# A change to a kernel

A Trainium2 kernel in raw Bass. Each change is traced through the code before it is run; then its result is given, and at the end why.

## The inputs

From the reference program:

~~~python
kernel_name = 'mk_prb_d1_jaxref_r8_5cb91b'
~~~

The reference program's inputs, by name, type and shape:

~~~text
L0_attn_x: float32 [16, 256, 128]
L0_attn_Wq: float32 [128, 128]
L0_attn_bq: float32 [128]
L0_attn_Wk: float32 [128, 128]
L0_attn_bk: float32 [128]
L0_attn_Wv: float32 [128, 128]
L0_attn_bv: float32 [128]
L0_attn_Wo: float32 [128, 128]
L0_attn_bo: float32 [128]
L0_attn_rel_k: float32 [257, 8]
L0_attn_rel_v: float32 [257, 8]
L0_ffn_W1: float32 [512, 128]
L0_ffn_b1: float32 [512]
L0_ffn_W2: float32 [128, 512]
L0_ffn_b2: float32 [128]
~~~

## The kernel

This version passes the check below. Parts that the changes do not touch are left out, as marked.

~~~python
import math
from contextlib import ExitStack
import numpy as np
import concourse.bass as bass
from concourse import mybir
F32 = mybir.dt.float32
F16 = mybir.dt.float16
BF16 = mybir.dt.bfloat16
U32 = mybir.dt.uint32
ALU = mybir.AluOpType
ACT = mybir.ActivationFunctionType
X_AXIS = mybir.AxisListType.X
B, S, D = 16, 256, 128
H = 16
HD = D // H
M = 128
NREL = 2 * M + 1
FF = 4 * D
P = 128
TOK = B * S
KH = S // P
FT = FF // P
G, HH = 4, 4
PARTS = 3
KR = PARTS * 32
QN = 32
NQB = S // QN
J, Q0 = 4, 8
BG = B // 8
UNITS = B
COLS = H * QN
CH = 4
NCH = TOK // (CH * P)
VD = HH * HD
VC = 2 * VD + 1
RC = 2 * HD + 1
QH = QN // 2
LO = COLS // 2
REL_PARTS = (4, 4, 4, 4, 5, 5, 6)
EW = 2 * S - 1 - 24
ESTART = EW - S
EWIN = S + Q0 - 1
PAD = S - 1 - M
NU = 2 * S - P
LN_EPS = 1e-5
Q_EPS = 1e-5
SCALE = 1.0 / math.sqrt(HD)
def wait(eng, sem, value):
    if isinstance(value, int) and value <= 0:
        return
    eng.wait_ge(sem, value)
def layer_kernel(nc, x, wqT, bq, wkT, bk, wvT, bv, woT, bo, rel_kT, rel_v, w1T, b1, w2T, b2, out):
    ctx = ExitStack()
    with ctx:
        def sb(name, shape, dt):
            return ctx.enter_context(nc.sbuf_tensor(name, shape, dt))
        def sem(name):
            return ctx.enter_context(nc.semaphore(name))
        q_dram = nc.dram_tensor("q_dram", (2, D, TOK), F16, kind="Internal").ap()
        relv_dram = nc.dram_tensor("relv_dram", (2 * S, HD), F32, kind="Internal").ap()
        y_dram = nc.dram_tensor("y_dram", (P, TOK // P, D), F32, kind="Internal").ap()
        identf = sb("identf", [P, P], F32)
        identb = sb("identb", [P, P], BF16)
        negid = sb("negid", [P, P], BF16)
        sel = sb("sel", [P, QN], F16)
        hmask = sb("hmask", [P, HH], F32)
        kst = sb("kst", [KR, G, TOK], F16)
        e4 = sb("e4", [KR, EW], F16)
        qbd = sb("qbd", [KR, 2, G, HH, J * 8 * Q0], F16)
        qrel = sb("qrel", [KR, H, J, 8 * Q0], F16)
        qrel_by_q = sb("qrel_by_q", [KR, 4, Q0, H * J, 2], F16)
        v_sb = sb("v_sb", [P, TOK // P, G, VC], F16)
        gv = sb("gv", [P, NU, RC], F16)
        ewin = sb("ewin", [KR, EWIN], F16)
        gwin = sb("gwin", [P, KH, QN, RC], F16)
        attT = sb("attT", [P, B, S], F32)
        xr = sb("xr", [P, BG, S, HD], F32)
# ... lines 78 to 95 left out
        q_hi, q_lo = carve([TOK], F16), carve([TOK], F16)
# ... lines 97 to 116 left out
        bcol = sb("bcol", [P, 2 + FT], F32)
# ... lines 118 to 137 left out
        ps_s = ctx.enter_context(nc.psum_tensor("ps_s", [P, 2, KH, COLS], F32))
        ps_t = ctx.enter_context(nc.psum_tensor("ps_t", [P, 512], F32))
        ps_o = ctx.enter_context(nc.psum_tensor("ps_o", [P, 512], F32))
        ps_r = ctx.enter_context(nc.psum_tensor("ps_r", [P, 512], F32))
        ps_y = ctx.enter_context(nc.psum_tensor("ps_y", [P, 512], F32))
        q_out = [sem(f"q_out{i}") for i in range(BG)]
        q_in = [sem(f"q_in{i}") for i in range(BG)]
        qrel_in, by_q_ready = sem("qrel_in"), sem("by_q_ready")
        kst_in, kst_last, y_out = sem("kst_in"), sem("kst_last"), sem("y_out")
        build_first(nc, locals())
        build_main(nc, locals())
def query_source(v, s, bg):
    return v["q_dram"].rearrange("s (h d) (a n c) -> s a h d n c", d=HD, a=BG, n=NQB)[1 if s == 2 else 0, bg]
def load_rel_queries(eng, v, qb, bg):
    for s in range(PARTS):
        src = query_source(v, s, bg)
        for k in range(4):
            rows = slice(32 * s + HD * k, 32 * s + HD * k + HD)
            own = src.rearrange("h d n c -> d h n c")[:, :, bass.ds(qb, 1), 64 * k:64 * k + 64][:, :, 0, :]
            eng.dma_start(v["qrel"][rows, :, k, :], own).then_inc(v["qrel_in"], 16)
def load_queries(eng, v, qb, bg):
    for s in range(PARTS):
        src = query_source(v, s, bg)
        for k in range(4):
            rows = slice(32 * s + HD * k, 32 * s + HD * k + HD)
            own = src.rearrange("(g k) d n c -> k d g n c", k=HH)[k, :, :, bass.ds(qb, 1), :][:, :, 0, :]
            eng.dma_start(v["qbd"][rows, bg, :, k, :], own).then_inc(v["q_in"][bg], 16)
def stack_keys(eng, v, i, signal):
    cols = bass.ds(i * (2 * CH * P), 2 * CH * P)
    for g in range(G):
        for s, part in enumerate(("k_hi", "k_lo", "k_hi")):
            eng.dma_start(v["kst"][32 * s:32 * s + 32, g, cols], v[part][32 * g:32 * g + 32, cols]).then_inc(signal, 16)
def save_rest(eng, v, i):
    own = bass.ds(i * (2 * CH), 2 * CH)
    eng.dma_start(v["y_dram"][:, own, :], v["x_sb"][:, own, :]).then_inc(v["y_out"], 16)
def build_first(nc, v):
    x, out = v["x"], v["out"]
    q_dram, relv_dram, y_dram = v["q_dram"], v["relv_dram"], v["y_dram"]
    w16, hf, xT16, bhl, pick = v["w16"], v["hf"], v["xT16"], v["bhl"], v["pick"]
    x_sb, xn, xT, hid = v["x_sb"], v["xn"], v["xT"], v["hid"]
    q_hi, q_lo, k_hi, k_lo = v["q_hi"], v["q_lo"], v["k_hi"], v["k_lo"]
    kst, e4, v_sb, gv, gvraw, eraw = v["kst"], v["e4"], v["v_sb"], v["gv"], v["gvraw"], v["eraw"]
    wqkv, bvb, bobb, bo2b, onesf, bcol = v["wqkv"], v["bvb"], v["bobb"], v["bo2b"], v["onesf"], v["bcol"]
    wthr, wneg = v["wthr"], v["wneg"]
# ... lines 182 to 184 left out
    ps_s, ps_t, ps_o, ps_r, ps_y = v["ps_s"], v["ps_t"], v["ps_o"], v["ps_r"], v["ps_y"]
    ps_f = ps_s[:, 1, 1, :]
    ctx = ExitStack()
    with ctx:
        def sem(name):
            return ctx.enter_context(nc.semaphore(name))
# ... lines 191 to 193 left out
        ones_ready, ident_ready, zero_ready = sem("ones_ready"), sem("ident_ready"), sem("zero_ready")
        dve_step, tab_ready, zero_q = sem("dve_step"), sem("tab_ready"), sem("zero_q")
        wabs_ready, gamma_ready, wq_ready = sem("wabs_ready"), sem("gamma_ready"), sem("wq_ready")
        var_ready, rstd_ready, xn_ready = sem("var_ready"), sem("rstd_ready"), sem("xn_ready")
        xnT_ready, xT_ready = sem("xnT_ready"), sem("xT_ready")
        q_ready, k_ready, v_ready = sem("q_ready"), sem("k_ready"), sem("v_ready")
        qhi_ready, khi_ready, qlo_ready, klo_ready = sem("qhi_ready"), sem("khi_ready"), sem("qlo_ready"), sem("klo_ready")
        v_copied, h_ready, hid_used, f_ready, y_ready = sem("v_copied"), sem("h_ready"), sem("hid_used"), sem("f_ready"), sem("y_ready")
        hhi_ready, hlo_ready, xhi_ready, xlo_ready = sem("hhi_ready"), sem("hlo_ready"), sem("xhi_ready"), sem("xlo_ready")
        bias_ready = sem("bias_ready")
        q_out, kst_in, y_out = v["q_out"], v["kst_in"], v["y_out"]
        block = ctx.enter_context(nc.Block())
        x_t = x.rearrange("b (h p) d -> p (b h) d", p=P)
        def loop(eng, body):
            for i in range(NCH // 2):
                body(i, i == NCH // 2 - 1)
        def tiles(i, p, n=CH):
            return bass.ds(i * (2 * n) + p * n, n)
        def by_pair(t):
            return t.rearrange("p (m x q y) -> p m x q y", m=NQB * J, x=B // 2, y=2)
        def save_queries(eng, bg):
            eng.wait_ge(qlo_ready, NCH // 2 * (bg + 1))
            for s, src in enumerate((q_hi, q_lo)):
                eng.dma_start(q_dram[s].rearrange("p (a m c) -> a p m c", a=BG, m=NQB * J)[bg],
                              src.rearrange("p (m a c) -> p m a c", a=BG, m=NQB * J)[:, :, bg, :]).then_inc(q_out[bg], 16)
        @block.sync
        def _(sp):
            half = TOK // P // 2
            sp.dma_start(x_sb[:, 0:CH, :], x_t[:, 0:CH, :]).then_inc(x_in[0], 16)
            sp.dma_start(x_sb[:, CH:2 * CH, :], x_t[:, CH:2 * CH, :]).then_inc(x_in[1], 16)
            sp.dma_start(wqkv[:, 0, :], v["wqT"]).then_inc(w_in, 16)
            sp.dma_start(wqkv[:, 1, :], v["wkT"]).then_inc(w_in, 16)
            sp.dma_start(wqkv[:, 2, :], v["wvT"]).then_inc(w_in, 16)
            sp.dma_start(bcol[:, 0:1], v["bq"].rearrange("(p o) -> p o", o=1)).then_inc(w_in, 16)
            sp.dma_start(bcol[:, 1:2], v["bk"].rearrange("(p o) -> p o", o=1)).then_inc(w_in, 16)
            with nc.allow_non_contiguous_dma(reason="512 bias values"):
                sp.dma_start(bcol[:, 2:2 + FT], v["b1"].rearrange("(t p) -> p t", p=P)).then_inc(w_in, 16)
            for t, src in ((bvb, "bv"), (bobb, "bo"), (bo2b, "b2")):
                sp.dma_start(t, v[src].rearrange("(o d) -> o d", o=1).to_broadcast([P, D])).then_inc(w_in, 16)
            sp.dma_start(x_sb[:, 2 * CH:half, :], x_t[:, 2 * CH:half, :]).then_inc(x_in[2], 16)
            sp.dma_start(x_sb[:, half:, :], x_t[:, half:, :]).then_inc(x_in[3], 16)
            sp.dma_start(relv_dram[0:PAD, :], v["rel_v"][0:1, :].to_broadcast([PAD, HD])).then_inc(relv_out, 16)
            sp.dma_start(relv_dram[PAD:PAD + NREL, :], v["rel_v"][:, :]).then_inc(relv_out, 16)
            sp.dma_start(relv_dram[PAD + NREL:2 * S, :],
                         v["rel_v"][NREL - 1:NREL, :].to_broadcast([2 * S - PAD - NREL, HD])).then_inc(relv_out, 16)
            sp.wait_ge(relv_out, 48)
            win = bass.AP(tensor=relv_dram.tensor, offset=0, ap=[[HD, P], [1, NU * HD]])
            sp.dma_start(gvraw.rearrange("p u d -> p (u d)"), win).then_inc(gv_in, 16)
            sp.wait_ge(pads_ready, 2)
            for s in range(PARTS):
                for j in range(J):
                    r0, c0 = 32 * s + HD * j, PAD - 24 + 8 * j
                    sp.dma_start(eraw[r0:r0 + HD, c0:c0 + NREL], v["rel_kT"]).then_inc(e_in, 16)
            for half, (i0, i1) in enumerate(((0, NCH // 4), (NCH // 4, NCH // 2 - 1))):
                for i in range(i0, i1):
                    sp.wait_ge(klo_ready, 2 * i + 2)
                    stack_keys(sp, v, i, kst_in)
                    sp.wait_ge(y_ready, 2 * i + 2)
                    save_rest(sp, v, i)
                if half == 0:
                    save_queries(sp, 0)
            sp.wait_ge(q_out[0], 32)
            sp.wait_ge(zero_q, 2)
            load_rel_queries(sp, v, 0, 0)
            load_queries(sp, v, 0, 0)
            save_queries(sp, 1)
        @block.scalar
        def _(act):
            act.dma_start(w1_sb[:, 0, :], v["w1T"]).then_inc(ff_in, 16)
            act.dma_start(w1_sb[:, 1, :].rearrange("p (t n) -> p t n", t=FT),
                          v["w2T"].rearrange("(t p) n -> p t n", p=P)).then_inc(ff_in, 16)
            with nc.allow_non_contiguous_dma(reason="end rows of rel_k"):
                for end in range(2):
                    src = bass.AP(tensor=v["rel_kT"].tensor, offset=end * (NREL - 1), ap=[[0, KR // HD], [NREL, HD], [1, 1]])
                    act.dma_start(rcol[:, end:end + 1], src).then_inc(pad_in, 16)
            def copy_xT(c, p):
                act.wait_ge(xnT_ready, c + 1)
                wait(act, v_ready, c - 1)
                nc.scalar.activation(xT[:, p, :], ps_t[:, :], ACT.Copy).then_inc(xT_ready, 1)
                nc.scalar.activation(xT16[:, p, 0, :], ps_t[:, :], ACT.Copy).then_inc(xhi_ready, 1)
            def hidden(c, f):
                act.wait_ge(h_ready, c * FT + f + 1)
                wait(act, hlo_ready, c * FT + f - 1)
                nc.scalar.activation(hf[:, f % 2, :], ps_s[:, 0, f % 2, :], ACT.Relu, bias=bcol[:, 2 + f:3 + f])
                wait(act, hid_used, (c - 1) * FT + f + 1)
                nc.scalar.activation(hid[:, 0, f, :], ps_s[:, 0, f % 2, :], ACT.Relu,
                                     bias=bcol[:, 2 + f:3 + f]).then_inc(hhi_ready, 1)
            copy_xT(0, 0)
            act.wait_ge(w_in, 144)
            def body(i, last):
                for p in range(2):
                    c = 2 * i + p
                    act.wait_ge(q_ready, c + 1)
                    for b in range(2):
                        dst = by_pair(q_hi)[:, :, bass.ds(2 * i + p, 1), :, b]
                        ins = nc.scalar.activation(dst[:, :, 0, :], ps_o[:, S * b:S * b + S].rearrange("p (m q) -> p m q", q=Q0),
                                                   ACT.Identity, bias=bcol[:, 0:1])
                    ins.then_inc(qhi_ready, 1)
                    if not (last and p == 1):
                        copy_xT(c + 1, 1 - p)
                    hidden(c, 0)
                    hidden(c, 1)
                    act.wait_ge(k_ready, c + 1)
                    nc.scalar.activation(k_hi[:, tiles(i, p, CH * P)], ps_r[:, :], ACT.Identity,
                                         bias=bcol[:, 1:2]).then_inc(khi_ready, 1)
                    hidden(c, 2)
                    hidden(c, 3)
            loop(act, body)
        @block.gpsimd
        def _(pool):
            nc.gpsimd.memset(identf[:, :], 0.0).then_inc(zero_ready, 1)
            nc.gpsimd.memset(onesf, 1.0).then_inc(ones_ready, 1)
            nc.gpsimd.memset(neghalf[:, :], -0.5).then_inc(ones_ready, 1)
            pool.wait_ge(zero_ready, 1)
            nc.gpsimd.affine_select(out=identf[:, :], in_=identf[:, :], compare_op=ALU.not_equal, fill=1.0, base=0,
                                    pattern=[[-1, P]], channel_multiplier=1).then_inc(ident_ready, 1)
            pool.wait_ge(ones_ready, 2)
            def inverse_deviation(c, p):
                pool.wait_ge(var_ready, c + 1)
                nc.gpsimd.tensor_tensor(rstd[:, p, :], vare[:, p, :], neghalf[:, :], ALU.pow).then_inc(rstd_ready, 1)
            def hidden_low(c, f):
                pool.wait_ge(hhi_ready, c * FT + f + 1)
                nc.gpsimd.tensor_tensor(hid[:, 1, f, :], hf[:, f % 2, :], hid[:, 0, f, :], ALU.subtract).then_inc(hlo_ready, 1)
            inverse_deviation(0, 0)
            inverse_deviation(1, 1)
            nc.gpsimd.memset(v["qbd"][:, :, :, :, :].rearrange("p s g h c -> p (s g h c)").bitcast(F32), 0.0).then_inc(zero_q, 1)
            def body(i, last):
                for p in range(2):
                    if not last:
                        inverse_deviation(2 * i + p + 2, p)
                    for f in range(FT):
                        hidden_low(2 * i + p, f)
                    if isinstance(i, int) and i + p == 0:
                        nc.gpsimd.memset(v["qrel"][:, :, :, :].rearrange("p h j c -> p (h j c)").bitcast(F32), 0.0).then_inc(zero_q, 1)
            loop(pool, body)
        @block.vector
        def _(dve):
# ... lines 331 to 388 left out
            mid = PAD + M
            nc.vector.tensor_copy(eraw[:, 0:mid], rcol[:, 0:1].to_broadcast([KR, mid])).then_inc(pads_ready, 1)
            nc.vector.tensor_copy(eraw[:, mid:], rcol[:, 1:2].to_broadcast([KR, EW - mid])).then_inc(pads_ready, 1)
            start = done[0]
            def body(i, last):
                done[0] = start + i * 6
                for p in range(2):
                    c = 2 * i + p
                    dve.wait_ge(qhi_ready, c + 1)
                    for b in range(2):
                        lo, hi = (by_pair(t)[:, :, bass.ds(2 * i + p, 1), :, b][:, :, 0, :]
                                  for t in (q_lo, q_hi))
                        ins = nc.vector.scalar_tensor_tensor(
                            out=lo, in0=ps_o[:, S * b:S * b + S].rearrange("p (m q) -> p m q", q=Q0),
                            scalar=bcol[:, 0:1], in1=hi, op0=ALU.add, op1=ALU.subtract)
                    ins.then_inc(qlo_ready, 1)
                    if not last:
                        statistics(i + 1, p, c + 2)
                    if not (last and p == 1):
                        dve.wait_ge(xhi_ready, c + 2)
                        nc.vector.tensor_tensor(xT16[:, 1 - p, 1, :], ps_t[:, :], xT16[:, 1 - p, 0, :],
                                                ALU.subtract).then_inc(xlo_ready, 1)
                    if not (isinstance(i, int) and c == 0):
                        add_hidden(c - 1, bass.ds(i * (2 * CH) + (p * CH - CH), CH))
                    dve.wait_ge(khi_ready, c + 1)
                    nc.vector.scalar_tensor_tensor(
                        out=k_lo[:, tiles(i, p, CH * P)], in0=ps_r[:, :], scalar=bcol[:, 1:2],
                        in1=k_hi[:, tiles(i, p, CH * P)], op0=ALU.add, op1=ALU.subtract).then_inc(klo_ready, 1)
                    if not last:
                        normalize(i + 1, p, c + 2)
                    dve.wait_ge(v_ready, c + 1)
                    v4 = ps_y[:, :].rearrange("p (t g e) -> p t g e", t=CH, g=G)
                    v_hi = v_sb[:, tiles(i, p), :, 0:VD]
                    nc.vector.tensor_copy(v_hi, v4).then_inc(v_copied, 1)
                    dve.wait_ge(v_copied, 2 * c + 1)
                    nc.vector.tensor_tensor(v_sb[:, tiles(i, p), :, VD + 1:VC], v4, v_hi,
                                            ALU.subtract).then_inc(v_copied, 1)
                    if isinstance(i, int) and i == 0 and p == 1:
                        dve.wait_ge(e_in, 16 * PARTS * J)
                        nc.vector.tensor_copy(e4[:, :], eraw[:, :]).then_inc(tab_ready, 1)
                        dve.wait_ge(tab_ready, 1)
                        nc.vector.tensor_tensor(e4[32:64, :], eraw[32:64, :], e4[32:64, :], ALU.subtract)
                        rel_v_table(0)
                    if last:
                        rel_v_table(1 + p)
            def add_hidden(c, own):
                dve.wait_ge(f_ready, c + 1)
                nc.vector.tensor_tensor(x_sb[:, own, :], ps_f.rearrange("p (t n) -> p t n", t=CH),
                                        x_sb[:, own, :], ALU.add).then_inc(y_ready, 1)
            def rel_v_table(third):
                dve.wait_ge(gv_in, 16)
                own = slice(NU // 3 * third, NU // 3 * third + NU // 3)
                nc.vector.tensor_copy(gv[:, own, 0:HD], gvraw[:, own, :]).then_inc(tab_ready, 1)
                dve.wait_ge(tab_ready, 2 + third)
                nc.vector.tensor_tensor(gv[:, own, HD + 1:RC], gvraw[:, own, :], gv[:, own, 0:HD], ALU.subtract)
# ... lines 444 to 461 left out
        def _(pe):
            def transpose(c, p):
                pe.wait_ge(xn_ready, c + 1)
                wait(pe, xlo_ready, c)
                for t in range(CH):
                    ins = nc.tensor.transpose(ps_t[:, P * t:P * t + P], xn[:, p, t, :], identf[:, :])
                ins.then_inc(xnT_ready, 1)
# ... lines 469 to 471 left out
            pe.wait_ge(ones_ready, 2)
            nc.tensor.matmul(ps_f[:, 0:2], onesf, wabs[:, :], start=True, stop=True).then_inc(gamma_ready, 1)
            pe.wait_ge(w_in, 144)
            def up(c, p, f):
                wait(pe, hhi_ready, c * FT + f - 1)
                for x in range(2):
                    ins = nc.tensor.matmul(ps_s[:, 0, f % 2, :], w16[:, 0, P * f:P * f + P], xT16[:, p, x, :],
                                           start=(x == 0), stop=(x == 1))
                ins.then_inc(h_ready, 1)
            def down(c):
                wait(pe, y_ready, c)
                for f in range(FT):
                    pe.wait_ge(hlo_ready, c * FT + f + 1)
                    for t in range(CH):
                        for x in range(2):
                            ins = nc.tensor.matmul(ps_f[:, P * t:P * t + P], hid[:, x, f, P * t:P * t + P],
                                                   w16[:, 1, P * f:P * f + P], start=(f == 0 and x == 0 and t == 0),
                                                   stop=False, skip_group_check=True)
                    ins.then_inc(hid_used, 1)
                add_bias(ps_f, 0).then_inc(f_ready, 1)
            def add_bias(bank, which):
                return nc.tensor.matmul(bank.rearrange("p (t n) -> p t n", t=CH), pick[0:64, :],
                                        bhl[0:64, which, :].rearrange("p (o n) -> p o n", o=1).to_broadcast([64, CH, D]),
                                        start=False, stop=True, skip_group_check=True)
            def body(i, last):
                for p in range(2):
                    c = 2 * i + p
                    pe.wait_ge(xT_ready, c + 1)
                    wait(pe, qlo_ready, c)
                    nc.tensor.matmul(ps_o[:, :], wqkv[:, 0, :], xT[:, p, :], start=True, stop=True).then_inc(q_ready, 1)
                    if not (last and p == 1):
                        transpose(c + 1, 1 - p)
                    if isinstance(i, int) and c == 0:
                        pe.wait_ge(wq_ready, 1)
                    pe.wait_ge(xlo_ready, c + 1)
                    up(c, p, 0)
                    up(c, p, 1)
                    if not (isinstance(i, int) and c == 0):
                        down(c - 1)
                    wait(pe, klo_ready, c)
                    nc.tensor.matmul(ps_r[:, :], wqkv[:, 1, :], xT[:, p, :], start=True, stop=True).then_inc(k_ready, 1)
                    up(c, p, 2)
                    up(c, p, 3)
                    wait(pe, v_copied, 2 * c)
                    if isinstance(i, int) and c == 0:
                        pe.wait_ge(bias_ready, 1)
                    for t in range(CH):
                        nc.tensor.matmul(ps_y[:, P * t:P * t + P], xT[:, p, P * t:P * t + P], wqkv[:, 2, :],
                                         start=(t == 0), stop=False, skip_group_check=True)
                    add_bias(ps_y[:, :], 1).then_inc(v_ready, 1)
            loop(pe, body)
            down(NCH - 1)
def build_main(nc, v):
    q_dram, q_out = v["q_dram"], v["q_out"]
    kst, e4, qbd, qrel, qrel_by_q, v_sb, gv, probs = v["kst"], v["e4"], v["qbd"], v["qrel"], v["qrel_by_q"], v["v_sb"], v["gv"], v["probs"]
    s0, p32, rsum = v["s0"], v["p32"], v["rsum"]
    attT, xr, mx, mcol = v["attT"], v["xr"], v["mx"], v["mcol"]
    obd2, gwin, ewin = v["obd2"], v["gwin"], v["ewin"]
    rden, rmask, obd, rrden, hmask, sel = v["rden"], v["rmask"], v["obd"], v["rrden"], v["hmask"], v["sel"]
    identb, negid = v["identb"], v["negid"]
    ps_s, ps_o, ps_r, ps_y = v["ps_s"], v["ps_o"], v["ps_r"], v["ps_y"]
    ps_tb = v["ps_t"][:, 0:COLS // 2].bitcast(BF16).rearrange("p (g n) -> p g n", g=G)
    o_ps = ps_o[:, 0:G * (VD + 1)].rearrange("p (g e) -> p g e", g=G)
    r_ps = ps_r[:, 0:QH * RC].rearrange("p (q e) -> p q e", e=RC)
    y_ps = ps_y[:, 0:8 * QN].rearrange("p (b q) -> p b q", b=8)
    NDMA = PARTS * 4
    qrel_words = qrel[:, :, :, :].rearrange("p h j c -> p (h j c)").bitcast(U32)
    by_q_words = qrel_by_q[:, :, :, :, :].rearrange("p x q m y -> p (x q m y)").bitcast(U32)
    BY_Q = ((), (), (), (0,), (1,), (2,), (), (3,))
    y_dram, out, identf, ps_t = v["y_dram"], v["out"], v["identf"], v["ps_t"]
    OUT_PARTS = [(bg, qh) for qh in range(KH) for bg in range(BG)]
    NT = TOK // P
    y_sb = v["big"][:, 0:NT * D].rearrange("p (t n) -> p t n", n=D)
    y_v, y_src = (t.rearrange("p (b h) d -> p h b d", h=KH) for t in (y_sb, y_dram))
# ... lines 546 to 551 left out
    ALL = NQB * UNITS
    ctx = ExitStack()
    with ctx:
        def sem(name):
            return ctx.enter_context(nc.semaphore(name))
# ... lines 557 to 563 left out
        rsum_ready, gwin_ready, ewin_ready = sem("rsum_ready"), sem("gwin_ready"), sem("ewin_ready")
# ... lines 565 to 571 left out
        block = ctx.enter_context(nc.Block())
        def loop(eng, body):
            for qb in range(NQB):
                body(qb, qb == NQB - 1)
# ... lines 576 to 584 left out
        def _(pool):
            def half_pair(x, half):
                src, dst = pair_words(x, Q0 // 2 * half, Q0 // 2)
                nc.gpsimd.tensor_copy(dst, src).then_inc(by_q_ready, 1)
            def body(qb, last):
                for k in range(UNITS):
                    n = UNITS * qb + k
                    for x in BY_Q[k % 8] if not (last and k >= 8) else ():
                        su = qb * BG + k // 8 + 1
                        pool.wait_ge(qrel_in, (su + 1) * (16 * NDMA))
                        pool.wait_ge(scores_ready, 8 * (su - 1) + 2 * x + 2)
                        pool.wait_ge(maxT_ready, n + 1)
                        half_pair(x, 0)
                        pool.wait_ge(half_copied, n + 2)
                        pool.wait_ge(scores_ready, n + 2)
                        half_pair(x, 1)
            loop(pool, body)
        @block.sync
        def _(sp):
            save_rest(sp, v, NCH // 2 - 1)
            stack_keys(sp, v, NCH // 2 - 1, v["kst_last"])
            def body(qb, last):
                for bg in range(BG):
                    su = qb * BG + bg
                    if isinstance(qb, int) and qb == 0:
                        if bg == 0:
                            continue
                        sp.wait_ge(q_out[bg], 32)
                    sp.wait_ge(by_q_ready, 8 * su)
                    load_rel_queries(sp, v, qb, bg)
                    wait(sp, scores_ready, 8 * (su - 1))
                    load_queries(sp, v, qb, bg)
            loop(sp, body)
            sp.wait_ge(max_ready, ALL)
            sp.dma_start(wo_sb, v["woT"]).then_inc(wo_in, 16)
            sp.wait_ge(rel_ready, 4 * NQB - 2)
            for m, (bg, qh) in enumerate(OUT_PARTS):
                sp.dma_start(y_v[:, qh, 8 * bg:8 * bg + 8, :], y_src[:, qh, 8 * bg:8 * bg + 8, :]).then_inc(y_in[m], 16)
            for m, (bg, qh) in enumerate(OUT_PARTS):
                sp.wait_ge(y_sum_ready, 2 * (m + 1))
                sp.dma_start(out_t[qh, :, 8 * bg:8 * bg + 8, :], y_v[:, qh, 8 * bg:8 * bg + 8, :]).then_inc(y_sum_out, 16)
            sp.wait_ge(y_sum_out, 16 * len(OUT_PARTS))
        @block.tensor
        def _(pe):
            def scores(qb, k):
# ... lines 630 to 633 left out
                if k == 0:
                    pe.wait_ge(ewin_ready, qb + 1)
                if isinstance(qb, int) and qb == 0 and S * k == (NCH - 2) * CH * P:
                    pe.wait_ge(v["kst_last"], 16 * PARTS * G)
                for kh in range(KH):
                    wait(pe, (exp0_ready, exp_ready)[kh], UNITS * qb + k - 1)
                    bank = ps_s[:, k % 2, kh, :]
                    for g in range(G):
                        rhs = qbd[:, k // 8, g, :, :].rearrange("p h (j x q y) -> p (h j) x q y", j=J, x=4, y=2)[:, :, k % 8 // 2, :, k % 2]
                        nc.tensor.matmul(bank[:, P * g:P * g + P], kst[:, g, S * k + P * kh:S * k + P * kh + P], rhs,
                                         start=(g == 0), stop=False, skip_group_check=True)
                    for q in range(Q0):
                        rhs = qrel_by_q[:, k % 8 // 2, q, :, k % 2]
                        lhsT = ewin[:, P * kh + Q0 - 1 - q:P * kh + Q0 - 1 - q + P]
                        ins = nc.tensor.matmul(bank.rearrange("p (m q) -> p m q", q=Q0)[:, :, q], lhsT, rhs,
                                               start=False, stop=(q == Q0 - 1), skip_group_check=True)
                    ins.then_inc((half_ready, scores_ready)[kh], 1)
            def pv(qb, k):
                n = UNITS * qb + k
                pe.wait_ge(hi_ready, n + 1)
                pe.wait_ge(lo_ready, KH * (n + 1))
                wait(pe, obd_ready, n)
                for g in range(G):
                    for kh in range(KH):
# ... lines 658 to 666 left out
            def transposed(qb, k):
                pe.wait_ge(obd_lo_ready, UNITS * qb + k + 1)
                if k % 8 == 0:
                    wait(pe, oT_copied, BG * qb + k // 8)
                for x in range(2):
                    ins = nc.tensor.matmul(y_ps[:, k % 8, :], obd2[:, k % 2, x, :, :, :].rearrange("p g h d -> p (g h d)"), sel[:, :],
                                           start=(x == 0), stop=(x == 1))
                ins.then_inc(oT_ready, 1)
            def relative(qb, bg, part):
                first, last = sum(REL_PARTS[:part]), sum(REL_PARTS[:part + 1])
                if first % QH == 0:
                    wait(pe, rsum_ready, 2 * (BG * qb + bg) + first // QH)
                if bg == 0:
                    pe.wait_ge(gwin_ready, QN // 8 * qb + (last - 1) // 8 + 1)
                for q in range(first, last):
                    for kh in range(KH):
# ... lines 683 to 727 left out
            def body(qb, last):
                for k in range(UNITS):
                    n = UNITS * qb + k
                    pe.wait_ge(max_ready, n + 1)
                    wait(pe, mcol_ready, n)
                    for g in range(G):
                        ins = nc.tensor.transpose(ps_tb[:, g, :], mx[:, P * g:P * g + P], identb[:, :])
                    ins.then_inc(maxT_ready, 1)
                    if k < UNITS - 1:
                        scores(qb, k + 1)
                    elif not last:
                        scores(qb + 1, 0)
                    if unit(qb, k - 3):
                        pv(*unit(qb, k - 3))
                    pe.wait_ge(mcol_ready, n + 1)
                    for kh in range(KH):
                        for g in range(G):
                            ins = nc.tensor.matmul(ps_s[:, k % 2, kh, P * g:P * g + P],
                                                   mcol[:, k % 2, g:g + 1].to_broadcast([P, P]), negid[:, :],
                                                   start=False, stop=(g == G - 1), skip_group_check=True)
                        ins.then_inc((shifted0, shifted)[kh], 1)
                    if unit(qb, k - 5):
                        transposed(*unit(qb, k - 5))
                    relative_step(qb, k)
# ... lines 752 to 779 left out
        def _(act):
# ... lines 781 to 784 left out
            def copy_half(qb, k):
                n = UNITS * qb + k
                act.wait_ge(half_ready, n + 1)
                wait(act, max_ready, n)
                nc.scalar.activation(s0[:, :], ps_s[:, k % 2, 0, :], ACT.Copy).then_inc(half_copied, 1)
# ... lines 790 to 796 left out
            def high_part(qb, k, kh):
                n = UNITS * qb + k
                if kh == 0:
# ... lines 800 to 802 left out
                    if isinstance(qb, int) and qb == 0 and k == 0:
                        act.wait_ge(q_out[1], 32)
                        act.wait_ge(v["y_out"], 16 * (NCH // 2))
                    if isinstance(qb, int) and qb == 0 and k == 8:
                        act.wait_ge(v["kst_last"], 16 * PARTS * G)
                else:
                    act.wait_ge(exp_ready, n + 1)
                nc.scalar.activation(probs[:, k // 8, 0, kh, k % 8, :], p32[:, k % 2, kh, :],
                                     ACT.Copy).then_inc((hi0_ready, hi_ready)[kh], 1)
            def high_outputs(qb, k):
                n = UNITS * qb + k
                act.wait_ge(obd_ready, n + 1)
                wait(act, oT_ready, n - 1)
                nc.scalar.activation(obd2[:, k % 2, 0, :, :, :], obd[:, k % 2, :, :, :], ACT.Copy).then_inc(obd_hi_ready, 1)
            def body(qb, last):
                for k in range(UNITS):
                    if unit(qb, k - 1):
                        exponentials(*unit(qb, k - 1))
                    if unit(qb, k - 5):
                        high_outputs(*unit(qb, k - 5))
                    if k == 13:
                        copy_oT(qb, 0)
                    if k == 5 and unit(qb, -1):
                        copy_oT(qb - 1, 1)
                    if unit(qb, k - 1):
                        high_part(*unit(qb, k - 1), 0)
                    if k < UNITS - 1:
                        copy_half(qb, k + 1)
                    elif not last:
                        copy_half(qb + 1, 0)
                    if unit(qb, k - 1):
                        high_part(*unit(qb, k - 1), 1)
                    if k == UNITS - 2 and not last:
                        act.wait_ge(scores_ready, UNITS * (qb + 1))
                        rel_k_window(qb + 1)
                    if 9 <= k < 9 + QN // 8:
                        piece = k - 9
                        if piece == 0 and unit(qb, -1):
                            act.wait_ge(rel_ready, 4 * qb)
                        first = QN - 8 - 8 * piece
                        for kh in range(KH):
                            win = gv[:, bass.ds(qb * -QN + (P * kh + S - QN + first), 8), :]
                            ins = nc.scalar.activation(gwin[:, kh, first:first + 8, :], win, ACT.Copy)
                        ins.then_inc(gwin_ready, 1)
            def rel_k_window(qb):
                nc.scalar.activation(ewin[:, :], e4[:, bass.ds(qb * -QN + (ESTART - Q0 + 1), EWIN)], ACT.Copy).then_inc(ewin_ready, 1)
            rel_k_window(0)
            copy_half(0, 0)
            loop(act, body)
            def components_together(m):
                for half in range(2):
                    act.wait_ge(d_ready, 2 * m + half + 1)
                    wait(act, relT_ready, 2 * (m - 1))
                    nc.scalar.activation(orel[:, m % 2, :, :, 4 * half:4 * half + 4],
                                         ps_s[:, 0, half, :].rearrange("p (d b h) -> p b h d", d=4, b=8),
                                         ACT.Copy).then_inc(orel_ready, 1)
            exponentials(NQB - 1, UNITS - 1)
            high_outputs(NQB - 1, UNITS - 5)
# ... lines 861 to 872 left out
        def _(dve):
            def maximum(qb, k):
                n = UNITS * qb + k
                dve.wait_ge(half_copied, n + 1)
                dve.wait_ge(scores_ready, n + 1)
                nc.vector.tensor_tensor(mx[:, :], s0[:, :], ps_s[:, k % 2, 1, :], ALU.max).then_inc(max_ready, 1)
            def low_part(qb, k, kh):
                dve.wait_ge((hi0_ready, hi_ready)[kh], UNITS * qb + k + 1)
                nc.vector.tensor_tensor(probs[:, k // 8, 1, kh, k % 8, :], p32[:, k % 2, kh, :],
                                        probs[:, k // 8, 0, kh, k % 8, :], ALU.subtract).then_inc(lo_ready, 1)
            def low_outputs(qb, k):
                dve.wait_ge(obd_hi_ready, UNITS * qb + k + 1)
                nc.vector.tensor_tensor(obd2[:, k % 2, 1, :, :, :], obd[:, k % 2, :, :, :], obd2[:, k % 2, 0, :, :, :],
                                        ALU.subtract).then_inc(obd_lo_ready, 1)
            def by_query(x):
                src, dst = pair_words(x, 0, Q0)
                nc.vector.tensor_copy(dst, src).then_inc(by_q_ready, 2)
            def denominators(qb, k):
                dve.wait_ge(pv_ready, UNITS * qb + k + 1)
                nc.vector.reciprocal(rden[:, :], o_ps[:, :, VD]).then_inc(rden_ready, 1)
# ... lines 893 to 912 left out
            def divide_relative(qb, bg, half):
                done = 2 * (BG * qb + bg) + half + 1
                dve.wait_ge(rrden_ready, done)
                dve.wait_ge(rsum_ready, done)
                nc.vector.tensor_tensor(xr[:, bg, bass.ds(qb * QN + QH * half, QH), :], rsum[:, :, :],
                                        rrden[:, :].rearrange("p (q o) -> p q o", o=1).to_broadcast([P, QH, HD]),
                                        ALU.mult).then_inc(rel_copied, 1)
# ... lines 920 to 925 left out
            def body(qb, last):
                for k in range(UNITS):
                    n = UNITS * qb + k
                    dve.wait_ge(maxT_ready, n + 1)
                    wait(dve, shifted, n - 1)
                    nc.vector.tensor_reduce(mcol[:, k % 2, :], ps_tb, X_AXIS, ALU.max).then_inc(mcol_ready, 1)
                    if unit(qb, k - 4):
                        mask_outputs(*unit(qb, k - 4))
                    if unit(qb, k - 5):
                        low_outputs(*unit(qb, k - 5))
                    rel = relative_of(qb, k)
                    if rel:
                        sum_relative(*rel)
                    if unit(qb, k - 1):
                        low_part(*unit(qb, k - 1), 0)
                    if k < UNITS - 1:
                        maximum(qb, k + 1)
                    elif not last:
                        maximum(qb + 1, 0)
                    if unit(qb, k - 3):
                        denominators(*unit(qb, k - 3))
                    if unit(qb, k - 1):
                        low_part(*unit(qb, k - 1), 1)
                    if unit(qb, k - 3):
                        denominators_by_head(*unit(qb, k - 3))
                    rel = relative_of(qb, k - 1) if k else None
                    if rel:
                        divide_relative(*rel)
            dve.wait_ge(qrel_in, 16 * NDMA)
            for x in range(4):
                by_query(x)
            maximum(0, 0)
            loop(dve, body)
            def outputs(k):
                denominators(NQB - 1, k)
                denominators_by_head(NQB - 1, k)
                mask_outputs(NQB - 1, k)
            def sum_terms(m):
                bg, qh = OUT_PARTS[m]
                dve.wait_ge(oT_copied, (BG * NQB // KH, BG * NQB - 1 + bg)[qh])
                for half in range(2):
                    dve.wait_ge(relT_ready, 2 * m + half + 1)
                    wait(dve, out_ready, 2 * (m - 1))
                    b0 = 8 * bg + 4 * half
                    nc.vector.tensor_tensor(oT[:, m % 2, 4 * P * half:4 * P * half + 4 * P].rearrange("p (b q) -> p b q", b=4),
# ... lines 971 to 1005 left out
def kernel(**inputs):
# ... lines 1007 to 1014 left out
    for name, short in names.items():
# ... lines 1016 to 1018 left out
        args[short] = nc.dram_tensor(f"in_{short}", a.shape, mybir.dt.from_np(a.dtype), kind="ExternalInput").ap()
    out = nc.dram_tensor("out", (B, S, D), F32, kind="ExternalOutput").ap()
# ... lines 1021 to 1024 left out
~~~

## The check

Each version is built for the chip and then run in the instruction-level simulator with its race detector on. The run must end, and the outputs must be finite and agree with the reference within bounds. A version can fail by a data race, a semaphore race, a deadlock, NaN or inf, wrong values, a read of memory that it has not written, or a refusal by the build. The simulator fills memory that was never written with NaN and refuses most reads of bytes that still belong to an earlier tile.

## Change 1, to the kernel above

~~~diff
--- before.py
+++ after.py
@@ -37,9 +37,9 @@
 QH = QN // 2
 LO = COLS // 2
 REL_PARTS = (4, 4, 4, 4, 5, 5, 6)
-EW = 2 * S - 1 - 24
+EW = 2 * S - J
 ESTART = EW - S
-EWIN = S + Q0 - 1
+EWIN = S + J * (Q0 - 1)
 PAD = S - 1 - M
 NU = 2 * S - P
 LN_EPS = 1e-5
@@ -57,6 +57,7 @@
         def sem(name):
             return ctx.enter_context(nc.semaphore(name))
         q_dram = nc.dram_tensor("q_dram", (2, D, TOK), F16, kind="Internal").ap()
+        qr_dram = nc.dram_tensor("qr_dram", (2, D, TOK), F16, kind="Internal").ap()
         relv_dram = nc.dram_tensor("relv_dram", (2 * S, HD), F32, kind="Internal").ap()
         y_dram = nc.dram_tensor("y_dram", (P, TOK // P, D), F32, kind="Internal").ap()
         identf = sb("identf", [P, P], F32)
@@ -66,9 +67,11 @@
         hmask = sb("hmask", [P, HH], F32)
         kst = sb("kst", [KR, G, TOK], F16)
         e4 = sb("e4", [KR, EW], F16)
-        qbd = sb("qbd", [KR, 2, G, HH, J * 8 * Q0], F16)
+        qbd = sb("qbd", [KR, 2, G, HH, 8 * QN], F16)
         qrel = sb("qrel", [KR, H, J, 8 * Q0], F16)
-        qrel_by_q = sb("qrel_by_q", [KR, 4, Q0, H * J, 2], F16)
+        by_q_room = sb("by_q_room", [P, 4 * Q0 * H * J * 2], F16)
+        qrel_by_q = by_q_room[0:KR, :].rearrange("p (x q m y) -> p x q m y", x=4, q=Q0, y=2)
+        q_nat = by_q_room[:, :].rearrange("p (i s n b q) -> p i s n b q", i=2, s=2, n=NQB, b=4)
         v_sb = sb("v_sb", [P, TOK // P, G, VC], F16)
         gv = sb("gv", [P, NU, RC], F16)
         ewin = sb("ewin", [KR, EWIN], F16)
@@ -141,23 +144,24 @@
         ps_r = ctx.enter_context(nc.psum_tensor("ps_r", [P, 512], F32))
         ps_y = ctx.enter_context(nc.psum_tensor("ps_y", [P, 512], F32))
         q_out = [sem(f"q_out{i}") for i in range(BG)]
+        nat_out = sem("nat_out")
         q_in = [sem(f"q_in{i}") for i in range(BG)]
         qrel_in, by_q_ready = sem("qrel_in"), sem("by_q_ready")
         kst_in, kst_last, y_out = sem("kst_in"), sem("kst_last"), sem("y_out")
         build_first(nc, locals())
         build_main(nc, locals())
-def query_source(v, s, bg):
-    return v["q_dram"].rearrange("s (h d) (a n c) -> s a h d n c", d=HD, a=BG, n=NQB)[1 if s == 2 else 0, bg]
+def query_source(t, s, bg):
+    return t.rearrange("s (h d) (a n c) -> s a h d n c", d=HD, a=BG, n=NQB)[1 if s == 2 else 0, bg]
 def load_rel_queries(eng, v, qb, bg):
     for s in range(PARTS):
-        src = query_source(v, s, bg)
+        src = query_source(v["qr_dram"], s, bg)
         for k in range(4):
             rows = slice(32 * s + HD * k, 32 * s + HD * k + HD)
             own = src.rearrange("h d n c -> d h n c")[:, :, bass.ds(qb, 1), 64 * k:64 * k + 64][:, :, 0, :]
             eng.dma_start(v["qrel"][rows, :, k, :], own).then_inc(v["qrel_in"], 16)
 def load_queries(eng, v, qb, bg):
     for s in range(PARTS):
-        src = query_source(v, s, bg)
+        src = query_source(v["q_dram"], s, bg)
         for k in range(4):
             rows = slice(32 * s + HD * k, 32 * s + HD * k + HD)
             own = src.rearrange("(g k) d n c -> k d g n c", k=HH)[k, :, :, bass.ds(qb, 1), :][:, :, 0, :]
@@ -172,7 +176,8 @@
     eng.dma_start(v["y_dram"][:, own, :], v["x_sb"][:, own, :]).then_inc(v["y_out"], 16)
 def build_first(nc, v):
     x, out = v["x"], v["out"]
-    q_dram, relv_dram, y_dram = v["q_dram"], v["relv_dram"], v["y_dram"]
+    q_dram, qr_dram, relv_dram, y_dram = v["q_dram"], v["qr_dram"], v["relv_dram"], v["y_dram"]
+    q_nat = v["q_nat"]
     w16, hf, xT16, bhl, pick = v["w16"], v["hf"], v["xT16"], v["bhl"], v["pick"]
     x_sb, xn, xT, hid = v["x_sb"], v["xn"], v["xT"], v["hid"]
     q_hi, q_lo, k_hi, k_lo = v["q_hi"], v["q_lo"], v["k_hi"], v["k_lo"]
@@ -197,10 +202,12 @@
         var_ready, rstd_ready, xn_ready = sem("var_ready"), sem("rstd_ready"), sem("xn_ready")
         xnT_ready, xT_ready = sem("xnT_ready"), sem("xT_ready")
         q_ready, k_ready, v_ready = sem("q_ready"), sem("k_ready"), sem("v_ready")
+        nat_hi_ready, nat_lo_ready = sem("nat_hi_ready"), sem("nat_lo_ready")
         qhi_ready, khi_ready, qlo_ready, klo_ready = sem("qhi_ready"), sem("khi_ready"), sem("qlo_ready"), sem("klo_ready")
         v_copied, h_ready, hid_used, f_ready, y_ready = sem("v_copied"), sem("h_ready"), sem("hid_used"), sem("f_ready"), sem("y_ready")
         hhi_ready, hlo_ready, xhi_ready, xlo_ready = sem("hhi_ready"), sem("hlo_ready"), sem("xhi_ready"), sem("xlo_ready")
         bias_ready = sem("bias_ready")
+        nat_out = v["nat_out"]
         q_out, kst_in, y_out = v["q_out"], v["kst_in"], v["y_out"]
         block = ctx.enter_context(nc.Block())
         x_t = x.rearrange("b (h p) d -> p (b h) d", p=P)
@@ -209,13 +216,21 @@
                 body(i, i == NCH // 2 - 1)
         def tiles(i, p, n=CH):
             return bass.ds(i * (2 * n) + p * n, n)
-        def by_pair(t):
-            return t.rearrange("p (m x q y) -> p m x q y", m=NQB * J, x=B // 2, y=2)
+        def natural(t):
+            return t.rearrange("p (b n q) -> p n b q", b=2, q=QN)
         def save_queries(eng, bg):
+            eng.wait_ge(qhi_ready, NCH // 2 * (bg + 1))
             eng.wait_ge(qlo_ready, NCH // 2 * (bg + 1))
             for s, src in enumerate((q_hi, q_lo)):
-                eng.dma_start(q_dram[s].rearrange("p (a m c) -> a p m c", a=BG, m=NQB * J)[bg],
+                eng.dma_start(qr_dram[s].rearrange("p (a m c) -> a p m c", a=BG, m=NQB * J)[bg],
                               src.rearrange("p (m a c) -> p m a c", a=BG, m=NQB * J)[:, :, bg, :]).then_inc(q_out[bg], 16)
+        def save_natural(eng, i):
+            eng.wait_ge(nat_hi_ready, 2 * i + 2)
+            eng.wait_ge(nat_lo_ready, 2 * i + 2)
+            bg, part = i // BG, i % BG
+            for s in range(2):
+                dst = q_dram[s].rearrange("p (a n x c) -> a x p n c", a=BG, n=NQB, x=2)[bg, part]
+                eng.dma_start(dst, q_nat[:, i % 2, s, :, :, :].rearrange("p n b q -> p n (b q)")).then_inc(nat_out, 16)
         @block.sync
         def _(sp):
             half = TOK // P // 2
@@ -242,12 +257,13 @@
             sp.wait_ge(pads_ready, 2)
             for s in range(PARTS):
                 for j in range(J):
-                    r0, c0 = 32 * s + HD * j, PAD - 24 + 8 * j
+                    r0, c0 = 32 * s + HD * j, PAD - (J - 1) + j
                     sp.dma_start(eraw[r0:r0 + HD, c0:c0 + NREL], v["rel_kT"]).then_inc(e_in, 16)
             for half, (i0, i1) in enumerate(((0, NCH // 4), (NCH // 4, NCH // 2 - 1))):
                 for i in range(i0, i1):
                     sp.wait_ge(klo_ready, 2 * i + 2)
                     stack_keys(sp, v, i, kst_in)
+                    save_natural(sp, i)
                     sp.wait_ge(y_ready, 2 * i + 2)
                     save_rest(sp, v, i)
                 if half == 0:
@@ -255,7 +271,9 @@
             sp.wait_ge(q_out[0], 32)
             sp.wait_ge(zero_q, 2)
             load_rel_queries(sp, v, 0, 0)
+            sp.wait_ge(nat_out, 64)
             load_queries(sp, v, 0, 0)
+            save_natural(sp, NCH // 2 - 1)
             save_queries(sp, 1)
         @block.scalar
         def _(act):
@@ -278,21 +296,30 @@
                 wait(act, hid_used, (c - 1) * FT + f + 1)
                 nc.scalar.activation(hid[:, 0, f, :], ps_s[:, 0, f % 2, :], ACT.Relu,
                                      bias=bcol[:, 2 + f:3 + f]).then_inc(hhi_ready, 1)
+            def residues(part, s, i, p):
+                own = part.rearrange("p (n j x q y) -> p n j x q y", n=NQB, j=J, x=B // 2, y=2)[:, :, :, 2 * i + p, :, :]
+                for b in range(2):
+                    ins = nc.scalar.activation(own[:, :, :, :, b], q_nat[:, i % 2, s, :, 2 * p + b, :].rearrange("p n (q j) -> p n j q", j=J),
+                                               ACT.Copy)
+                return ins
             copy_xT(0, 0)
             act.wait_ge(w_in, 144)
             def body(i, last):
                 for p in range(2):
                     c = 2 * i + p
                     act.wait_ge(q_ready, c + 1)
-                    for b in range(2):
-                        dst = by_pair(q_hi)[:, :, bass.ds(2 * i + p, 1), :, b]
-                        ins = nc.scalar.activation(dst[:, :, 0, :], ps_o[:, S * b:S * b + S].rearrange("p (m q) -> p m q", q=Q0),
-                                                   ACT.Identity, bias=bcol[:, 0:1])
-                    ins.then_inc(qhi_ready, 1)
+                    if p == 0 and i >= 2:
+                        act.wait_ge(nat_out, 32 * (i - 1))
+                    nc.scalar.activation(q_nat[:, i % 2, 0, :, 2 * p:2 * p + 2, :], natural(ps_o[:, :]),
+                                         ACT.Identity, bias=bcol[:, 0:1]).then_inc(nat_hi_ready, 1)
+                    act.wait_ge(nat_hi_ready, c + 1)
+                    residues(q_hi, 0, i, p).then_inc(qhi_ready, 1)
                     if not (last and p == 1):
                         copy_xT(c + 1, 1 - p)
                     hidden(c, 0)
                     hidden(c, 1)
+                    act.wait_ge(nat_lo_ready, c + 1)
+                    residues(q_lo, 1, i, p).then_inc(qlo_ready, 1)
                     act.wait_ge(k_ready, c + 1)
                     nc.scalar.activation(k_hi[:, tiles(i, p, CH * P)], ps_r[:, :], ACT.Identity,
                                          bias=bcol[:, 1:2]).then_inc(khi_ready, 1)
@@ -394,14 +421,13 @@
                 done[0] = start + i * 6
                 for p in range(2):
                     c = 2 * i + p
-                    dve.wait_ge(qhi_ready, c + 1)
+                    dve.wait_ge(nat_hi_ready, c + 1)
                     for b in range(2):
-                        lo, hi = (by_pair(t)[:, :, bass.ds(2 * i + p, 1), :, b][:, :, 0, :]
-                                  for t in (q_lo, q_hi))
+                        hi, lo = (q_nat[:, i % 2, s, :, 2 * p + b, :] for s in range(2))
                         ins = nc.vector.scalar_tensor_tensor(
-                            out=lo, in0=ps_o[:, S * b:S * b + S].rearrange("p (m q) -> p m q", q=Q0),
+                            out=lo, in0=ps_o[:, S * b:S * b + S].rearrange("p (n q) -> p n q", q=QN),
                             scalar=bcol[:, 0:1], in1=hi, op0=ALU.add, op1=ALU.subtract)
-                    ins.then_inc(qlo_ready, 1)
+                    ins.then_inc(nat_lo_ready, 1)
                     if not last:
                         statistics(i + 1, p, c + 2)
                     if not (last and p == 1):
@@ -497,7 +523,7 @@
                 for p in range(2):
                     c = 2 * i + p
                     pe.wait_ge(xT_ready, c + 1)
-                    wait(pe, qlo_ready, c)
+                    wait(pe, nat_lo_ready, c)
                     nc.tensor.matmul(ps_o[:, :], wqkv[:, 0, :], xT[:, p, :], start=True, stop=True).then_inc(q_ready, 1)
                     if not (last and p == 1):
                         transpose(c + 1, 1 - p)
@@ -522,7 +548,7 @@
             loop(pe, body)
             down(NCH - 1)
 def build_main(nc, v):
-    q_dram, q_out = v["q_dram"], v["q_out"]
+    q_out, nat_out = v["q_out"], v["nat_out"]
     kst, e4, qbd, qrel, qrel_by_q, v_sb, gv, probs = v["kst"], v["e4"], v["qbd"], v["qrel"], v["qrel_by_q"], v["v_sb"], v["gv"], v["probs"]
     s0, p32, rsum = v["s0"], v["p32"], v["rsum"]
     attT, xr, mx, mcol = v["attT"], v["xr"], v["mx"], v["mcol"]
@@ -536,7 +562,7 @@
     y_ps = ps_y[:, 0:8 * QN].rearrange("p (b q) -> p b q", b=8)
     NDMA = PARTS * 4
     qrel_words = qrel[:, :, :, :].rearrange("p h j c -> p (h j c)").bitcast(U32)
-    by_q_words = qrel_by_q[:, :, :, :, :].rearrange("p x q m y -> p (x q m y)").bitcast(U32)
+    by_q_words = v["by_q_room"][0:KR, :].bitcast(U32)
     BY_Q = ((), (), (), (0,), (1,), (2,), (), (3,))
     y_dram, out, identf, ps_t = v["y_dram"], v["out"], v["identf"], v["ps_t"]
     OUT_PARTS = [(bg, qh) for qh in range(KH) for bg in range(BG)]
@@ -610,6 +636,7 @@
                         if bg == 0:
                             continue
                         sp.wait_ge(q_out[bg], 32)
+                        sp.wait_ge(nat_out, 64 * (bg + 1))
                     sp.wait_ge(by_q_ready, 8 * su)
                     load_rel_queries(sp, v, qb, bg)
                     wait(sp, scores_ready, 8 * (su - 1))
@@ -639,13 +666,14 @@
                     wait(pe, (exp0_ready, exp_ready)[kh], UNITS * qb + k - 1)
                     bank = ps_s[:, k % 2, kh, :]
                     for g in range(G):
-                        rhs = qbd[:, k // 8, g, :, :].rearrange("p h (j x q y) -> p (h j) x q y", j=J, x=4, y=2)[:, :, k % 8 // 2, :, k % 2]
+                        rhs = qbd[:, k // 8, g, :, QN * (k % 8):QN * (k % 8) + QN]
                         nc.tensor.matmul(bank[:, P * g:P * g + P], kst[:, g, S * k + P * kh:S * k + P * kh + P], rhs,
                                          start=(g == 0), stop=False, skip_group_check=True)
                     for q in range(Q0):
                         rhs = qrel_by_q[:, k % 8 // 2, q, :, k % 2]
-                        lhsT = ewin[:, P * kh + Q0 - 1 - q:P * kh + Q0 - 1 - q + P]
-                        ins = nc.tensor.matmul(bank.rearrange("p (m q) -> p m q", q=Q0)[:, :, q], lhsT, rhs,
+                        first = P * kh + J * (Q0 - 1 - q)
+                        ins = nc.tensor.matmul(bank.rearrange("p (h q j) -> p h q j", q=Q0, j=J)[:, :, q, :], ewin[:, first:first + P],
+                                               rhs.rearrange("p (h j) -> p h j", j=J),
                                                start=False, stop=(q == Q0 - 1), skip_group_check=True)
                     ins.then_inc((half_ready, scores_ready)[kh], 1)
             def pv(qb, k):
@@ -845,7 +873,7 @@
                             ins = nc.scalar.activation(gwin[:, kh, first:first + 8, :], win, ACT.Copy)
                         ins.then_inc(gwin_ready, 1)
             def rel_k_window(qb):
-                nc.scalar.activation(ewin[:, :], e4[:, bass.ds(qb * -QN + (ESTART - Q0 + 1), EWIN)], ACT.Copy).then_inc(ewin_ready, 1)
+                nc.scalar.activation(ewin[:, :], e4[:, bass.ds(qb * -QN + (ESTART - J * (Q0 - 1)), EWIN)], ACT.Copy).then_inc(ewin_ready, 1)
             rel_k_window(0)
             copy_half(0, 0)
             loop(act, body)
@@ -953,6 +981,8 @@
                         divide_relative(*rel)
             dve.wait_ge(qrel_in, 16 * NDMA)
             for x in range(4):
+                if x % 2 == 0:
+                    dve.wait_ge(nat_out, 32 * (NCH // 2 - 1 + x // 2))
                 by_query(x)
             maximum(0, 0)
             loop(dve, body)
~~~

### Trace

1. Hunks in diff order.
- `EW` goes from 487 to 508, so `ESTART` goes from 231 to 252. `EWIN` goes from 263 to 284.
- `qr_dram` is new in DRAM.
- `qbd` keeps 256 columns per head. `by_q_room` is [128, 4096] F16 and is viewed as `qrel_by_q` and as `q_nat`.
- `nat_out` is new. `query_source` takes a tensor; relative queries load from `qr_dram`, plain ones from `q_dram`.
- `nat_hi_ready` and `nat_lo_ready` are new. `by_pair` becomes `natural`. `save_queries` gains a `qhi_ready` wait and `save_natural` is added.
- `eraw` rows start at `PAD - (J - 1) + j`.
- SP gains `save_natural` calls and `wait_ge(nat_out, 64)`.
- ACT writes `q_nat` and then `residues`. DVE writes the low part into `q_nat`. PE waits on `nat_lo_ready`.
- In main: a `nat_out` wait for bg 1, new `rhs` and `bank` views in `scores`, a new `ewin` start, and `nat_out` waits before `by_query`.

2. Does the relative window stay inside `e4`? `rel_k_window` starts at 252 - 28 - 32·qb. For qb=0 that is 224..508, exactly `EW`. For qb=3 it is 128..412, and for qb=7 it is 0..284. The `eraw` copies reach 127 + 257 = 384. The pads meet at `mid` = 255, which every row's table covers. All bounds hold.

3. Is the relative index right? For q' and j, the e4 column is 224 - 32qb + 28 - 4q' + key. Subtracting the row start 124 + j gives 128 + key - (32qb + 4q' + j), the distance plus M for query 4q' + j. The output view `(h q j)` at `[:, :, q, :]` writes column 32h + 4q' + j. That is natural query order, and the old 8j + q was natural too, so later readers see the same order.

4. Do `residues` and `qr_dram` agree? `q_hi` is `(n j x q y)` with sizes 8, 4, 8, 8, 2, total 4096. The source `(q j)` yields query 4q + j. x = 2i+p splits as a·4 + x', so `(m a c)` has c = 64 and bg = c//4. `load_rel_queries` takes columns 64k..64k+64 into row block k, which is j. The two layouts agree. The ACT views have three free dims (n, j, q).

5. Does `q_dram` agree with `qbd`? `save_natural` uses a = i//2, x = i%2 and c = 128 for (b, q). Batch is 4i + 2p + b, so inside a group it is 4x + 2p + b. `load_queries` reads 256 = (x b q), and `scores` takes `QN * (k % 8)`. At i=3, p=1, b=1 the batch is 15, k%8 = 7, columns 224..256. These match.

6. Space and legality. 2·2·8·4·32 = 4096 and 4·8·64·2 = 4096, so the alias fits. Growth is tens of bytes. `ps_o` is read by ACT and DVE as fp32 and the output is F16 in SBUF, which is legal. `carve`'s body is left out.

7. `ps_o` traffic: PE matmul c waits for `nat_lo_ready` c. DVE waits for `nat_hi_ready` c+1 before reading. ACT's residues now read SBUF, so `ps_o` has no later reader. Every bank access is ordered.

8. Can the new chain deadlock? ACT at c gives nat_hi, DVE gives nat_lo, then ACT runs `residues(q_lo…)` after `hidden(c, 1)`. DVE needs nothing later than nat_hi for that. At i=2 ACT waits for `nat_out` 32. SP issues `save_natural(sp, 0)` after `klo_ready` 2, before its `y_ready` wait. At i=3 it needs 64. Save 1 follows `y_ready` 2, which add_hidden(1) supplies at c=2. No cycle appears.

9. Which increments can meet ACT's `act.wait_ge(nat_out, 32 * (i - 1))`? Each save issues two DMAs of 16, so save 0 supplies 32 and save 1 another 32. Between them SP waits only for `y_ready`, `klo_ready` and the nat readies, never for `nat_out`. Save 1 needs `nat_hi_ready` 4 and `nat_lo_ready` 4. Both are reached during i=1, before ACT's i=2 wait is necessarily past. Four DMAs can therefore be in flight on one semaphore, up to 64, while ACT waits for 32. At i=3 the target is 64. Save 2 needs `nat_hi_ready` 6, reached only in i=2, but it can be in flight too, giving 96.

10. Does queue order close it? All saves are issued by SP. The Trainium skill's DMA page says completion is not FIFO per issuing engine. It says a wait on a shared semaphore can pass before the earlier DMA has landed, because a later DMA's early engine completions fill the count. So 32 may be met with part of save 0 still reading slot 0, while ACT then writes `q_nat[:, 0, 0, …]`.

11. The other partial waits. SP's `wait_ge(nat_out, 64)` comes after saves 0, 1 and 2 were issued, total 96. It guards `load_queries(sp, v, 0, 0)`, which reads what saves 0 and 1 wrote in `q_dram`. DVE's first wait is 32·3 = 96 with save 3 issued in the first block, so 128 is possible. Only the second DVE wait and SP's `64 * (bg + 1)` = 128 ask for the full total.

12. Do printed lines of the base use such partial counts? `w_in` 144 is nine DMAs, the total; `e_in`, `relv_out`, `y_out` and each `q_out[bg]` are totals. `x_in` and `y_in` are split per piece. `kst_last` is kept apart from `kst_in`, so a wait for the earlier stacks is not mixed with the last one. `qrel_in` is a running count, but each next batch is gated by `by_q_ready`, whose increments follow a wait on the previous one. `nat_out` has no such gate.

13. Is the alias otherwise ordered? `by_query` x = 0, 1 covers words of slot 0 and x = 2, 3 slot 1, so the split matches i%2. ACT's residue reads end in the first block. SP's `save_queries(sp, 1)` waits for `qhi_ready` 8 and `qlo_ready` 8. Bodies of `pair_words` and the omitted part of `scores` are not visible.

14. Weighing. Layouts, window arithmetic, banks and progress all close. What stays open is the single semaphore `nat_out`, with several saves in flight and waits for 32, 64 and 96 that different DMAs' increments can meet. The first wait met is ACT's at i=2. The forecast is a semaphore race. The remaining doubt is whether the detector treats one engine's DMA increments as ordered, in which case the version would pass.

Verdict before the run: it fails with a semaphore race (chance of passing: 33 in 100).

### Result

The version failed with a semaphore race.

~~~text
SemaphoreRace: SP (I-117) increments semaphore 102:nat_out from 32 to 48 and is not ordered after Activation (I-320)'s wait for it >= 32, which can be met by SP (I-98) (incremented it to 16), SP (I-99) (incremented it to 32) and also by SP (I-99) (incremented it to 32) and this update: on hardware the wait may pass after either.
~~~

## Trying a fix

Steps 9 and 10 found it: Activation (I-320)'s wait for nat_out >= 32 counts save 0's I-98 and I-99, while save 1's I-117 may add its 16 early. DVE's wait for 96 in step 11 shares the slip. One semaphore per q_nat slot separates adjacent saves and serves all.

~~~diff
--- before.py
+++ after.py
@@ -145,5 +145,5 @@
         ps_y = ctx.enter_context(nc.psum_tensor("ps_y", [P, 512], F32))
         q_out = [sem(f"q_out{i}") for i in range(BG)]
-        nat_out = sem("nat_out")
+        nat_out = [sem(f"nat_out{i}") for i in range(2)]
         q_in = [sem(f"q_in{i}") for i in range(BG)]
         qrel_in, by_q_ready = sem("qrel_in"), sem("by_q_ready")
@@ -231,5 +231,5 @@
             for s in range(2):
                 dst = q_dram[s].rearrange("p (a n x c) -> a x p n c", a=BG, n=NQB, x=2)[bg, part]
-                eng.dma_start(dst, q_nat[:, i % 2, s, :, :, :].rearrange("p n b q -> p n (b q)")).then_inc(nat_out, 16)
+                eng.dma_start(dst, q_nat[:, i % 2, s, :, :, :].rearrange("p n b q -> p n (b q)")).then_inc(nat_out[i % 2], 16)
         @block.sync
         def _(sp):
@@ -272,5 +272,6 @@
             sp.wait_ge(zero_q, 2)
             load_rel_queries(sp, v, 0, 0)
-            sp.wait_ge(nat_out, 64)
+            sp.wait_ge(nat_out[0], 32)
+            sp.wait_ge(nat_out[1], 32)
             load_queries(sp, v, 0, 0)
             save_natural(sp, NCH // 2 - 1)
@@ -310,5 +311,5 @@
                     act.wait_ge(q_ready, c + 1)
                     if p == 0 and i >= 2:
-                        act.wait_ge(nat_out, 32 * (i - 1))
+                        act.wait_ge(nat_out[i % 2], 32 * (i // 2))
                     nc.scalar.activation(q_nat[:, i % 2, 0, :, 2 * p:2 * p + 2, :], natural(ps_o[:, :]),
                                          ACT.Identity, bias=bcol[:, 0:1]).then_inc(nat_hi_ready, 1)
@@ -637,5 +638,6 @@
                             continue
                         sp.wait_ge(q_out[bg], 32)
-                        sp.wait_ge(nat_out, 64 * (bg + 1))
+                        for slot in range(2):
+                            sp.wait_ge(nat_out[slot], 32 * (bg + 1))
                     sp.wait_ge(by_q_ready, 8 * su)
                     load_rel_queries(sp, v, qb, bg)
@@ -983,5 +985,5 @@
             for x in range(4):
                 if x % 2 == 0:
-                    dve.wait_ge(nat_out, 32 * (NCH // 2 - 1 + x // 2))
+                    dve.wait_ge(nat_out[x // 2], 32 * (NCH // 4))
                 by_query(x)
             maximum(0, 0)
~~~

Saves 0 and 2 raise slot 0's semaphore, saves 1 and 3 slot 1's. Save 2 follows nat_hi_ready 6, hence ACT's wait for save 0; save 3 likewise follows the wait for save 1. SP's two waits for 32 are covered by the same order, and every wait for 64 asks for a slot's total. One more semaphore is needed, a small risk. A data race or value fault hidden behind the first message remains possible, but the printed layouts and orders close. Chance of passing: 85 in 100.

The patched version passed the check.

The run confirms that one semaphore per `q_nat` slot removes the race; the patched version was not run on a chip. The patch cures the fault and keeps the double-buffered saves: save 1 may still be in flight when ACT reuses slot 0. It costs one more semaphore. The edits at SP's and DVE's waits are not proven one by one, since no run tested them alone; no other printed place needs mending.

## Why change 1 failed

The deciding rule is the one for a wait for at least a count: an increment that it did not count, and that could meet it in the place of one that it counted, must be ordered after the wait, or after the increments that it counted. That DMAs in flight can fill each other's count is stated on the Trainium skill's DMA page. Before the change, each chunk had its own columns of `q_hi` and `q_lo`, and each `q_out[bg]` was awaited at its total of 32.

The result on a chip could be wrong (inferred, not run): ACT may overwrite slot 0 of `q_nat` while save 0 still reads it, putting wrong queries in `q_dram`.

The trace in hindsight. The forecast was right. Steps 9 and 10 decided it, and both hold. The result settles step 14's doubt whether the detector orders DMA increments issued by one engine: it does not. Step 11's other partial waits, SP's for 64 and DVE's for 96, are not named in the message, which reports one race only. The patched version turns them into 32 on each of two semaphores and `32 * (NCH // 4)`, which is 64, on `nat_out[x // 2]`. The 64 is each semaphore's total. SP's 32 on `nat_out[0]` is still below it, with save 2 already issued, but save 2 follows ACT's wait for that same 32, so save 0 alone has met it. Step 13 left `pair_words` unseen, but nothing in the finding rested on it.

To carry over. When a change adds a double-buffered DMA store with one running semaphore, check for each wait below the total whether a later save's DMAs can be issued before it passes without being ordered after the increments that it counts; SP's issue order does not separate their increments.
